# A change to a kernel

A Trainium2 kernel in raw Bass. Each change is traced through the code before it is run; then its result is given, and at the end why.

## The inputs

From the reference program:

~~~python
kernel_name = 'mk_cond_resid_d1_seqx_r4_1c5ae6'
~~~

The reference program's inputs, by name, type and shape:

~~~text
x: float32 [128, 64, 256]
cond_1024: float32 [128, 256]
L0_cond_w_q: float32 [256, 256]
L0_cond_b_q: float32 [256]
L0_cond_w_k: float32 [256, 256]
L0_cond_b_k: float32 [256]
L0_cond_w_v: float32 [256, 256]
L0_cond_b_v: float32 [256]
L0_cond_w_o: float32 [256, 256]
L0_cond_b_o: float32 [256]
L0_cond_w_f1: float32 [256, 1024]
L0_cond_b_f1: float32 [1024]
L0_cond_w_f2: float32 [1024, 256]
L0_cond_b_f2: float32 [256]
L0_cond_w_ada: float32 [256, 1536]
L0_cond_b_ada: float32 [1536]
~~~

## The kernel

This version passes the check below. Parts that the changes do not touch are left out, as marked.

~~~python
import math
from contextlib import ExitStack
import numpy as np
import concourse.bass as bass
from concourse import mybir
F32 = mybir.dt.float32
BF16 = mybir.dt.bfloat16
F16 = mybir.dt.float16
ALU = mybir.AluOpType
ACT = mybir.ActivationFunctionType
AX = mybir.AxisListType
P = 128
# ... lines 13 to 22 left out
def after(eng, sem, count):
    if isinstance(count, int) and count <= 0:
        return
    eng.wait_ge(sem, count)
def build(nc, x, cond, w_q, b_q, w_k, b_k, w_v, b_v, w_o, b_o, w_f1, b_f1, w_f2, b_f2, w_ada, b_ada, out):
    B, S, D = x.shape
# ... lines 29 to 31 left out
    C = D // P
    FC = FF // P
    TB = P // S
    T = B // TB
    HALF = T // 2
    RATIO = _beta(HD / 2, 0.5) / _beta(D / 2, 0.5)
    G = H // 2
    VW = HD + 1
    NF = 3 * H + 3
    SCALE = 1.0 / math.sqrt(HD)
    assert TB == 2 and C == 2 and H == 16 and HD == 16
    with ExitStack() as ctx:
        def sb(name, shape, dt=F32):
            return ctx.enter_context(nc.sbuf_tensor(name, shape, dt))
        def ps(name, shape):
            return ctx.enter_context(nc.psum_tensor(name, shape, F32))
        def sem(name):
            return ctx.enter_context(nc.semaphore(name))
        mod_dram = nc.dram_tensor("mod_rows", (B, 3 * D), F32).ap()
        mod2_dram = nc.dram_tensor("mod2_rows", (T // 2, TB, 2, 2 * D), F32).ap()
        gate2_dram = nc.dram_tensor("gate2_rows", (T // 2, TB, 2, D), F32).ap()
        x_all = sb("x_all", [P, T, D])
        g_all = sb("g_all", [P, T, D])
        flat = g_all[:, :, :].rearrange("p t d -> p (t d)")
        at = [0]
        def scratch(n):
            at[0] += n
            return flat[:, at[0] - n:at[0]]
        w1 = scratch(C * FF).rearrange("p (c n) -> p c n", c=C)
        w1T = scratch(FC * D).rearrange("p (c n) -> p c n", c=FC)
        w2 = scratch(FC * D).rearrange("p (c n) -> p c n", c=FC)
        b1rep = scratch(FC * P).rearrange("p (c n) -> p c n", c=FC)
        wada = scratch(C * 6 * D).rearrange("p (c n) -> p c n", c=C)
        bada = scratch(6 * D)[0:1, :]
        ada = scratch(6 * D)
        condr = scratch(D)
        condT = scratch(D).rearrange("p (c n) -> p c n", c=C)
        b1col = scratch(FC)
        b1row = scratch(P)[0:FC, :]
        wqkv = sb("wqkv", [P, C, 3 * D])
        wo = sb("wo", [P, C, D])
        wff = sb("wff", [P, C, 2 * D])
# ... lines 74 to 80 stand in the diff
        not_first = sb("not_first", [P, 2])
        bb = sb("bb", [P, 1])
        ident = sb("ident", [P, P])
        bn = sb("bn", [P, T, 6])
        arrays = sb("arrays", [P, 26, T])
        stats = sb("stats", [P, T, 4])
        mod = sb("mod", [P, 2, 2 * D])
        gate = sb("gate", [P, 2, D])
        lnx = sb("lnx", [P, D])
        t = sb("t", [P, D])
        tT = sb("tT", [P, 2, C, P])
        u = sb("u", [P, 2, 3 * D])
        usq = sb("usq", [P, 3 * D])
        ss_t = sb("ss_t", [P, 2])
        rt = sb("rt", [P, 2])
        ct = sb("ct", [P, 2])
        hs = sb("hs", [P, NF])
        lnh = sb("lnh", [P, NF])
        y0 = sb("y0", [P, NF])
        nw = sb("nw", [P, 4, NF])
        roots = sb("roots", [P, NF])
        rlim = sb("rlim", [P, 3])
# ... lines 103 to 110 left out
        oT = sb("oT", [P, 2, TB, S])
        z = sb("z", [P, D])
        st = sb("st", [P, 2, 4])
        junk = sb("junk", [P, 4, D], BF16)
# ... lines 115 to 120 left out
        fgs = ([u[:, :, :].rearrange("p a n -> p (a n)")[:, 2 * D * n:2 * D * n + 2 * D] for n in range(3)]
               + [usq[:, 0:2 * D], tT[:, :, :, :].rearrange("p a c n -> p (a c n)"),
                  wqkv[:, :, :].rearrange("p c n -> p (c n)")[:, 4 * D:6 * D],
                  v[:, :, :, :].rearrange("p a h n -> p (a h n)")[:, 0:2 * D], wo[:, :, :].rearrange("p c n -> p (c n)")])
        fgs = [b.rearrange("p (j d) -> p j d", j=2) for b in fgs]
        diags = [[(b[:, 0:P], b[:, P:2 * P]) for b in pair] for pair in (
            (z[:, :], o[:, :, :, :].rearrange("p b g d -> p (b g d)")),
            (oT[:, :, :, :].rearrange("p e b s -> p (e b s)"), bqkv[:, 2 * D:3 * D]))]
        xa = sb("xa", [P, 2, D])
        gates2 = (gate[:, :, :], bqkv[:, 0:2 * D].rearrange("p (j d) -> p j d", j=2))
# ... lines 131 to 137 left out
        t2T = qk4[:, :, :, :, :].rearrange("p a h r d -> p (a h r d)").bitcast(F32).rearrange(
            "p (k j c n) -> p k j c n", k=2, j=2, c=C)
# ... lines 140 to 160 left out
        p_oz = ps("p_oz", [P, 512])
# ... lines 162 to 165 left out
        w1_in = sem("w1_in"); w2_in = sem("w2_in"); b1_in = sem("b1_in")
        wqkv_in = sem("wqkv_in"); rows_in = sem("rows_in")
        x_in = [sem(f"x_in{k}") for k in range(8)]
        ident_made = sem("ident_made"); consts_made = sem("consts_made")
        condT_psum = sem("condT_psum"); condT_made = sem("condT_made")
        ada_psum = sem("ada_psum"); ada_made = sem("ada_made"); scale_plus = sem("scale_plus")
        mod_stored = sem("mod_stored"); ada_stored = sem("ada_stored")
        w1T_psum = sem("w1T_psum"); w1T_made = sem("w1T_made"); b1rep_made = sem("b1rep_made")
        ffw_psum = sem("ffw_psum"); ffw_made = sem("ffw_made"); ff_bias_made = sem("ff_bias_made")
        ones_set = sem("ones_set")
        bn_done = sem("bn_done")
        vec_step = sem("vec_step"); vec_asks = sem("vec_asks"); act_answers = sem("act_answers")
        mod_in = [sem(f"mod_in{k}") for k in range(2)]
        gate_in = [sem(f"gate_in{k}") for k in range(2)]
        ln_half = sem("ln_half"); t_ready = sem("t_ready"); t_squared = sem("t_squared")
        rt_ready = sem("rt_ready"); ln_rows = sem("ln_rows"); ct_ready = sem("ct_ready")
        tT_psum = sem("tT_psum"); tT_ready = sem("tT_ready")
        qkv_psum = sem("qkv_psum"); u_ready = sem("u_ready"); u_squared = sem("u_squared")
        heads_summed = sem("heads_summed"); rows_summed = sem("rows_summed"); roots_ready = sem("roots_ready"); rlim_ready = sem("rlim_ready")
        ln_taken = sem("ln_taken"); y0_ready = sem("y0_ready"); newton = sem("newton"); fac_ready = sem("fac_ready");
        qk_ready = sem("qk_ready"); high_ready = sem("high_ready"); low_ready = sem("low_ready"); again_ready = sem("again_ready"); v_ready = sem("v_ready")
        rows_begun = sem("rows_begun"); qkT_in = sem("qkT_in")
# ... lines 188 to 201 stand in the diff
        ff_psum = sem("ff_psum"); qf_ready = sem("qf_ready"); hh_ready = sem("hh_ready"); rh_ready = sem("rh_ready"); ch_ready = sem("ch_ready")
        ff_ready = sem("ff_ready"); fg_ready = sem("fg_ready")
        ff_squared = sem("ff_squared"); fg_squared = sem("fg_squared"); xf_summed = sem("xf_summed")
        rf_ready = sem("rf_ready"); fin_step = sem("fin_step"); th_ready = sem("th_ready")
        ina_ready = sem("ina_ready"); al2_ready = sem("al2_ready"); be2_ready = sem("be2_ready"); diag_ready = sem("diag_ready")
        be2_half = sem("be2_half"); out_psum = sem("out_psum"); out_ready = sem("out_ready"); out_stored = sem("out_stored"); tail_half = sem("tail_half"); tail_ready = sem("tail_ready")
        (MEAN, VAR, XX, R1, OMX, ALPHA, BETA, MEAN1, R2, XX1, OMX1, W0, W1_, W2_, W3, W4, W5, W6, W7, W8,
         W9, W10, W11, W12, W13, Y1, ZMEAN, ZVAR, COV, AA, AB2, BB) = range(32)
        VAR1 = Y0 = R1
        def row(k):
            if k >= 26:
                return bn[:, :, :].rearrange("p t k -> p (t k)")[:, (k - 26) * T:(k - 25) * T]
            return arrays[:, k, :]
        x_t = x.rearrange("(t b) s d -> (b s) t d", b=TB)
        out_t = out.rearrange("(t b) s d -> (b s) t d", b=TB)
        def bcast(vec, n):
            return vec.rearrange("(a n) -> a n", a=1).broadcast_to([P, n])
        def mod_row(i, b, lo, hi):
            return mod_dram[bass.ds(TB * i + b, 1), lo:hi].broadcast_to([S, hi - lo])
        def pair_row(dram, i, b):
            row_ = dram[bass.ds(i, 1), b, :, :].rearrange("a j n -> a (j n)")
            return row_.broadcast_to([S, row_.shape[-1]])
        L_A, L_B, L_C, L_D, L_E, L_H, L_L, L_G = 0, 1, 2, 3, 4, 5, 6, 7
        FIRST = 8
        M_A, M_Q, M_B, M_N, M_P, M_D, M_O = 0, 1, 2, 6, 7, 8, 9
        TURN = 8
# ... lines 228 to 238 left out
        def count(n):
            return min(n, T) if isinstance(n, int) else n
        def run_tiles(eng, slot):
            run_slots(eng, slot, FIRST, T, T + L_G)
# ... lines 243 to 245 left out
        def on(h, off, lag, items=T):
            return not isinstance(h, int) or 0 <= 2 * h + off - lag < items
        def at_start(h, off):
            return isinstance(h, int) and h == 0 and off == 0
        def on2(h, off, lag):
            return not isinstance(h, int) or 0 <= TURN * h + off - lag < HALF
        def on_sum(h, off, lag):
            return not isinstance(h, int) or 0 <= TURN * h + off - lag < HALF - TAIL
        def group_at(h, off, lag):
            if (off - lag) % GROUP or not on2(h, off, lag):
                return None
            return (TURN // GROUP) * h + (off - lag) // GROUP
        def parity(off, lag):
            return ((off - lag) % TURN) // GROUP
        block = ctx.enter_context(nc.Block())
        @block.sync
        def _(sp):
            sp.dma_start(condr, cond[:, :]).then_inc(cond_in, 16)
            sp.dma_start(wada, w_ada.rearrange("(c p) n -> p c n", p=P)).then_inc(wada_in, 16)
            sp.dma_start(bada, b_ada.rearrange("(a n) -> a n", a=1)).then_inc(bada_in, 16)
            for k in range(8):
                n = T // 8
                sp.dma_start(x_all[:, n * k:n * k + n, :], x_t[:, n * k:n * k + n, :]).then_inc(x_in[k], 16)
            for k, (w, b) in enumerate(((w_q, b_q), (w_k, b_k), (w_v, b_v))):
                sp.dma_start(wqkv[:, :, k * D:k * D + D], w.rearrange("(c p) n -> p c n", p=P)).then_inc(wqkv_in, 16)
# ... lines 271 to 277 stand in the diff
                if on(h, off, L_A):
                    i, k = 2 * h + off, off % 2
                    after(sp, t_ready, i - 1)
                    for b in range(TB):
                        sp.dma_start(mod[S * b:S * b + S, k, :], mod_row(i, b, 0, 2 * D)).then_inc(mod_in[k], 16)
                if on(h, off, L_H):
                    i, k = 2 * h + off - L_H, (off - L_H) % 2
                    sp.wait_ge(again_ready, 2 * i + 2)
                    after(sp, s_psum, i)
# ... lines 287 to 294 stand in the diff
            run_tiles(sp, slot)
            def slot2(h, off):
                if on2(h, off, M_A):
                    i, k = TURN * h + off - M_A, (off - M_A) % 2
                    after(sp, t2_ready, 2 * (i - 1))
                    for b in range(TB):
                        sp.dma_start(mods2[k][S * b:S * b + S, :, :].rearrange("p j n -> p (j n)"),
                                     pair_row(mod2_dram, i, b)).then_inc(mod2_in[k], 16)
                if on2(h, off, M_Q):
                    i, k = TURN * h + off - M_Q, (off - M_Q) % 2
                    after(sp, fg_ready, 2 * (i - 1))
                    for b in range(TB):
                        sp.dma_start(gates2[k][S * b:S * b + S, :, :].rearrange("p j n -> p (j n)"),
                                     pair_row(gate2_dram, i, b)).then_inc(gate2_in[k], 16)
                if on2(h, off, M_O):
                    i = TURN * h + off - M_O
                    if on_sum(h, off, M_O):
                        sp.wait_ge(out_ready, i + 1)
                    else:
                        sp.wait_ge(tail_ready, 2 * (i - (HALF - TAIL)) + 2)
                    sp.dma_start(out_t[:, bass.ds(2 * i, 2), :], x_all[:, bass.ds(2 * i, 2), :]).then_inc(out_stored, 16)
            sp.wait_ge(ada_stored, 64)
            sp.wait_ge(t_ready, T)
            sp.wait_ge(zg_ready, T)
            sp.wait_ge(u_ready, T)
            sp.wait_ge(o_psum, T)
            run_pairs(sp, slot2)
            sp.wait_ge(out_stored, 16 * HALF)
        @block.gpsimd
        def _(pool):
            pool.memset(ident[:, :], 0.0).then_inc(ident_made, 1)
            pool.wait_ge(ident_made, 1)
            pool.affine_select(out=ident[:, :], in_=ident[:, :], compare_op=ALU.not_equal, fill=1.0,
                               base=0, pattern=[[-1, P]], channel_multiplier=1).then_inc(ident_made, 1)
            pool.memset(c_fac[:, 0:2 * H], -0.5 * AM * QK_UP)
            pool.memset(c_fac[:, 2 * H:3 * H], -0.5 * AM / RATIO)
            pool.memset(c_fac[:, 3 * H:3 * H + 2], -0.5 * AM * RATIO * QK_UP)
            pool.memset(c_fac[:, 3 * H + 2:NF], -0.5 * AM)
            pool.memset(c_lim[:, 0:2], RATIO * QK_UP)
            pool.memset(c_lim[:, 2:3], 1.0)
            pool.memset(c_three[:, :], 3.0)
            pool.memset(c_mhalf[:, :], -0.5)
# ... lines 337 to 342 stand in the diff
                pool.wait_ge(t_squared, i + 1)
                after(pool, ct_ready, i - 1)
                pool.tensor_tensor(rt[:, k:k + 1], ss_t[:, k:k + 1], c_mhalf[:, 0:1], ALU.pow).then_inc(rt_ready, 1)
            def head_roots(i):
                pool.wait_ge(y0_ready, i + 1)
                pool.wait_ge(rows_summed, i + 1)
                after(pool, roots_ready, i)
                pool.tensor_tensor(nw[:, 0, :], y0[:, :], y0[:, :], ALU.mult).then_inc(newton, 1)
                pool.wait_ge(newton, 4 * i + 1)
                pool.tensor_tensor(nw[:, 1, :], nw[:, 0, :], hs[:, :], ALU.mult).then_inc(newton, 1)
                pool.wait_ge(newton, 4 * i + 2)
                pool.tensor_tensor(nw[:, 2, :], nw[:, 1, :], c_three[:, :], ALU.subtract).then_inc(newton, 1)
                pool.wait_ge(newton, 4 * i + 3)
                pool.tensor_tensor(nw[:, 3, :], nw[:, 2, :], y0[:, :], ALU.mult).then_inc(newton, 1)
                pool.wait_ge(newton, 4 * i + 4)
                after(pool, fac_ready, i)
                pool.tensor_tensor(roots[:, :], nw[:, 3, :], c_fac[:, :], ALU.mult).then_inc(roots_ready, 1)
            def scale_v(i, k):
                pool.wait_ge(fac_ready, i + 1)
                pool.wait_ge(ones_set, 1)
                after(pool, o_psum, i - 1)
                pool.tensor_tensor(v[:, k, :, 0:HD], u[:, k, 2 * D:3 * D].rearrange("p (h d) -> p h d", d=HD),
                                   fac[:, 2 * H:3 * H].unsqueeze(2).broadcast_to([P, H, HD]), ALU.mult).then_inc(v_ready, 1)
            def low_parts(i, k):
# ... lines 367 to 371 left out
                pool.tensor_tensor(low, qk[:, :].rearrange("p (a h d) -> p a h d", a=2, d=HD), big[:, :, :, 0, :],
                                   ALU.subtract).then_inc(low_ready, 1)
            def keep_stats(i, k):
                pool.wait_ge(z_squared, i + 1)
                pool.wait_ge(zg_squared, i + 1)
                pool.wait_ge(xg_summed, i + 1)
                pool.tensor_copy(stats[:, bass.ds(i, 1), :].rearrange("p a n -> p (a n)"), st[:, k, :]).then_inc(stats_kept, 1)
            def slot(h, off):
                if on(h, off, L_C):
                    token_root(2 * h + off - L_C, (off - L_C) % 2)
                if on(h, off, L_E):
                    low_parts(2 * h + off - L_E, (off - L_E) % 2)
                    scale_v(2 * h + off - L_E, (off - L_E) % 2)
                if on(h, off, L_D):
                    head_roots(2 * h + off - L_D)
                if on(h, off, L_G):
                    keep_stats(2 * h + off - L_G, (off - L_G) % 2)
# ... lines 389 to 433 left out
        def _(act):
# ... lines 435 to 443 left out
            act.activation(ada[:, 4 * D:6 * D], p_oz[:, :], ACT.Copy).then_inc(ada_made, 1)
# ... lines 445 to 469 left out
            for m in range(C):
# ... lines 471 to 473 left out
            act.activation(bias_left[0:3, OUT_COLS], p_oz[0:3, 0:D], ACT.Copy).then_inc(ffw_made, 1)
            act.activation(bias_left[0:3, :].rearrange("p (b n) -> p b n", n=P)[:, NORM_COLS, :],
                           p_oz[0:3, D:2 * D].rearrange("p (b n) -> p b n", n=P), ACT.Copy, scale=2.0).then_inc(ffw_made, 1)
# ... lines 477 to 480 left out
            def evac_oT(i):
                act.wait_ge(oT_psum, i + 1)
                after(act, z_psum, i)
                act.activation(oT[:, :, :, :].rearrange("p e b s -> p b e s"), p_oz[:, 0:D].rearrange("p (b e s) -> p b e s", b=TB, e=2),
                               ACT.Copy).then_inc(oT_ready, 1)
            def evac_tT(i, k):
                act.wait_ge(tT_psum, i + 1)
                after(act, qkv_psum, i - 1)
                act.activation(tT[:, k, :, :].rearrange("p c n -> p (c n)"), p_t[:, 0:D], ACT.Copy).then_inc(tT_ready, 1)
            def square_u(i, k):
                act.wait_ge(u_ready, i + 1)
                after(act, heads_summed, i)
                act.activation(usq[:, :], u[:, k, :], ACT.Square).then_inc(u_squared, 1)
            def square_t(i, k):
                act.wait_ge(t_ready, i + 1)
                after(act, rt_ready, i - 1)
                after(act, t_squared, i)
                act.activation(junk[:, 0, :], t[:, :], ACT.Square, accum_out=ss_t[:, k:k + 1]).then_inc(t_squared, 1)
            def inverse_norms(i):
                act.wait_ge(rows_summed, i + 1)
                after(act, y0_ready, i)
                act.activation(lnh[:, :], hs[:, :], ACT.Ln, bias=c_tiny[:, 0:1]).then_inc(ln_taken, 1)
                act.wait_ge(ln_taken, i + 1)
# ... lines 504 to 513 stand in the diff
                act.activation(junk[:, 2, :], g_all[:, bass.ds(i, 1), :].rearrange("p a d -> p (a d)"),
                               ACT.Square, accum_out=st[:, k, 3:4]).then_inc(zg_squared, 1)
            def exp_scores(i):
                act.wait_ge(s_psum, i + 1)
                after(act, o_psum, i)
                act.activation(pT[:, :, :, :].rearrange("p e g n -> p (e g n)"), p_s[:, :],
                               ACT.Exp, scale=SCALE / (QK_UP * QK_UP)).then_inc(p_ready, 1)
            def slot(h, off):
                if on(h, off, L_D):
                    square_u(2 * h + off - L_D, (off - L_D) % 2)
                if on(h, off, L_B):
                    evac_tT(2 * h + off - L_B, (off - L_B) % 2)
                if on(h, off, L_G):
                    square_z(2 * h + off - L_G, (off - L_G) % 2)
                if on(h, off, L_E):
                    high_parts(2 * h + off - L_E, (off - L_E) % 2)
                if on(h, off, L_A):
                    square_t(2 * h + off - L_A, (off - L_A) % 2)
                if on(h, off, L_D):
                    inverse_norms(2 * h + off - L_D)
                if on(h, off, L_L):
                    evac_oT(2 * h + off - L_L)
                if on(h, off, L_H):
                    exp_scores(2 * h + off - L_H)
                if on(h, off, L_G):
                    square_zg(2 * h + off - L_G, (off - L_G) % 2)
# ... lines 540 to 555 left out
            def square_t2(i, j, k):
# ... lines 557 to 560 left out
                act.activation(junk2[:, 0, j, :], t2[:, k, j, :], ACT.Square, accum_out=ss2[:, j:j + 1]).then_inc(t2_squared, 1)
# ... lines 562 to 570 left out
            def square_ff(i, j, q, col):
# ... lines 572 to 574 left out
                act.activation(junk2[:, 1, j, :], ff[:, j, :], ACT.Square, accum_out=fst[:, q, 0, col + j:col + j + 1]).then_inc(ff_squared, 1)
            def square_fg(i, j, r, q, col):
# ... lines 577 to 579 left out
                act.activation(junk2[:, 2, j, :], fgs[r][:, j, :], ACT.Square, accum_out=fst[:, q, 1, col + j:col + j + 1]).then_inc(fg_squared, 1)
# ... lines 581 to 583 left out
            def diagonals(i, k, q, col, g):
# ... lines 585 to 587 left out
                for j in range(2):
                    for n, fac2 in enumerate((al2, be2)):
                        act.activation(diags[k][j][n], ident[:, :], ACT.Copy, scale=fac2[:, q, col + j:col + j + 1]).then_inc(diag_ready, 1)
# ... lines 591 to 623 left out
        def _(pe):
            pe.wait_ge(ident_made, 2)
            pe.wait_ge(cond_in, 16)
            for c in range(C):
                pe.transpose(p_t[:, c * P:c * P + P], condr[:, c * P:c * P + P], ident[:, :])
            pe.wait_ge(b1_in, 16)
            pe.transpose(p_t[:, D:D + FC], b1row, ident[0:FC, 0:FC]).then_inc(condT_psum, 1)
            pe.wait_ge(w1_in, 16)
            for k in range(FC // 2):
                after(pe, w1T_made, k - 1)
                for m in range(4):
                    fc, c = 2 * k + m // 2, m % 2
                    mm = pe.transpose(s_bank[2 + k % 2][:, m * P:m * P + P], w1[:, c, fc * P:fc * P + P], ident[:, :])
                mm.then_inc(w1T_psum, 1)
# ... lines 638 to 642 left out
            for n, bank in enumerate((p_qkv[:, 0:512], p_qkv[:, 512:1024], p_oz[:, :])):
                for c in range(C):
                    pe.matmul(bank, condT[:, c, :], wada[:, c, n * 512:n * 512 + 512], start=c == 0, stop=False)
                mm = pe.matmul(bank, one_row, bada[:, n * 512:n * 512 + 512], start=False, stop=True)
            mm.then_inc(ada_psum, 1)
            pe.wait_ge(w1T_made, FC // 2)
            pe.wait_ge(w2_in, 16)
            pe.wait_ge(b1rep_made, 2)
            pe.wait_ge(ada_made, 2)
            def inner_sum(dst, lhs, rhs):
                for fc in range(FC):
                    mm = pe.matmul(dst, lhs(fc), rhs(fc), start=fc == 0, stop=fc == FC - 1)
                return mm
            for m in range(C):
                w1Tm = lambda fc: w1T[:, fc, m * P:m * P + P]
                inner_sum(p_s[:, m * 512:m * 512 + D], w1Tm, lambda fc: w2[:, fc, :])
                inner_sum(s_bank[2 + m][:, m * P:D], w1Tm, lambda fc: w1T[:, fc, m * P:D])
            inner_sum(p_oz[:, 0:D], lambda fc: b1rep[:, fc, :], lambda fc: w2[:, fc, :])
            inner_sum(p_oz[:, D:2 * D], lambda fc: b1rep[:, fc, :], lambda fc: w1T[:, fc, :])
            inner_sum(p_t[:, 2:3], lambda fc: b1rep[:, fc, :], lambda fc: b1col[:, fc:fc + 1]).then_inc(ffw_psum, 1)
            pe.wait_ge(ffw_made, 1)
            pe.wait_ge(wqkv_in, 96)
            pe.wait_ge(rows_in, 64)
            def transpose_t(i):
                pe.wait_ge(t_ready, i + 1)
                after(pe, tT_ready, i)
                for c in range(C):
                    mm = pe.transpose(p_t[:, c * P:c * P + P], t[:, c * P:c * P + P], ident[:, :])
# ... lines 671 to 685 stand in the diff
                after(pe, p_ready, i)
            def scores(i):
                for g in range(G):
                    for e in range(2):
                        rows = slice(64 * e, 64 * e + 64)
                        for b in range(TB):
                            tok = slice(S * b, S * b + S)
                            col = 512 * e + S * g
                            mm = pe.matmul(p_s[tok, col:col + S], qkT[rows, 1, g, tok], qkT[rows, 0, g, tok], start=True, stop=True,
                                           skip_group_check=True)
                mm.then_inc(s_psum, 1)
            def qkv(i, k, a):
                if a == 0:
                    pe.wait_ge(tT_ready, i + 1)
                    after(pe, u_ready, i)
                for c in range(C):
                    mm = pe.matmul(p_qkv[:, a * D:a * D + D], tT[:, k, c, :], wqkv[:, c, a * D:a * D + D], start=c == 0, stop=c == C - 1)
                return mm
            def attend(i, k):
                pe.wait_ge(p_ready, i + 1)
                pe.wait_ge(v_ready, i + 1)
                after(pe, o_ready, i)
                pe.sem_inc(attend_begun, 1)
                for g in range(G):
                    for b in range(TB):
                        keys = slice(S * b, S * b + S)
                        for e in range(2):
                            col = 512 * b + g * VW
                            mm = pe.matmul(p_o[S * e:S * e + S, col:col + VW], pT[keys, e, g, :], v[keys, k, 2 * g + e, :],
                                           start=True, stop=True, skip_group_check=True)
                mm.then_inc(o_psum, 1)
            def slot(h, off):
                if isinstance(h, int) and 2 * h + off == 2:
                    pe.wait_ge(ffw_made, 8)
                if on(h, off, L_B):
                    transpose_t(2 * h + off - L_B)
                if on(h, off, L_C):
# ... lines 723 to 725 left out
                if on(h, off, L_L):
                    attend(2 * h + off - L_L, (off - L_L) % 2)
                if on(h, off, L_C):
                    qkv(i, k, 2).then_inc(qkv_psum, 1)
                if on(h, off, L_L):
                    output_waits(2 * h + off - L_L)
                if on(h, off, L_H):
                    scores_wait(2 * h + off - L_H)
                if on(h, off, L_L):
                    transpose_o(2 * h + off - L_L)
                if on(h, off, L_H):
                    scores(2 * h + off - L_H)
                if on(h, off, L_L):
                    project_o(2 * h + off - L_L)
            run_tiles(pe, slot)
            def transpose_t2(i, k):
                pe.wait_ge(t2s_ready, 2 * i + 2)
                after(pe, t2T_ready, i)
                for m in range(4):
                    mm = pe.transpose(p_t[:, m * P:m * P + P], t2s[:, k, m // 2, (m % 2) * P:(m % 2) * P + P], ident[:, :])
                mm.then_inc(t2T_psum, 1)
            def inner_start(i, k):
                after(pe, qf_ready, 2 * (i - 1))
                after(pe, ff_ready, 2 * (i - 1))
                for j in range(2):
                    pe.matmul((p_qkv, p_s)[k][:, 512 * j:512 * j + 512], ones16[:, :], ff_bias[:, :], start=True, stop=False)
            def inner(i, j, k):
                pe.wait_ge(t2T_ready, i + 1)
                for c in range(C):
                    mm = pe.matmul((p_qkv, p_s)[k][:, 512 * j + c * P:512 * j + 512], t2T[:, k, j, c, :], wff[:, c, c * P:2 * D],
                                   start=False, stop=c == C - 1)
                mm.then_inc(ff_psum, 1)
            def add_up(i, k, r):
# ... lines 759 to 761 left out
                for j in range(2):
                    acc = s_bank[2 + k][:, j * D:j * D + D]
                    xt, x1 = (big[:, bass.ds(2 * i + j, 1), :].rearrange("p a d -> p (a d)") for big in (x_all, g_all))
                    pe.matmul(acc, ident[:, :], xt, start=True, stop=False)
                    pe.matmul(acc, diags[k][j][0], x1, start=False, stop=False)
                    mm = pe.matmul(acc, diags[k][j][1], fgs[r][:, j, :], start=False, stop=True)
                mm.then_inc(out_psum, 1)
# ... lines 769 to 782 left out
        def _(dve):
# ... lines 784 to 788 left out
            dve.tensor_copy(b1rep, b1col.unsqueeze(2).broadcast_to([P, FC, P])).then_inc(b1rep_made, 1)
# ... lines 790 to 792 left out
            n = T // 8
# ... lines 794 to 838 left out
            def log_map_norm(var):
                take()
                stt(W8, W8, 0.5, W4, ALU.mult, ALU.mult)
                tt(W10, W10, W8, ALU.subtract)
# ... lines 843 to 851 left out
            def tile_of(big, i):
                return big[:, bass.ds(i, 1), :].rearrange("p a d -> p (a d)")
            def modulate(i, k, half):
                dve.wait_ge(mod_in[k], 32 * half + 32)
                after(dve, t_ready, i)
                dve.scalar_tensor_tensor(out=lnx[:, :], in0=tile_of(x_all, i), scalar=arrays[:, MEAN, bass.ds(i, 1)],
                                         in1=mod[:, k, D:2 * D], op0=ALU.subtract, op1=ALU.mult).then_inc(ln_half, 1)
            dve.wait_ge(bn_done, T)
            part = lambda k: bn[:, :, k]
            add = lambda dst, a, b, f: step(dve.tensor_tensor(row(dst), a, b, f))
            add(MEAN, part(1), part(4), ALU.add)
            ts(MEAN, MEAN, 0.5, ALU.mult)
            add(W0, part(1), part(4), ALU.subtract)
            add(W1_, part(2), part(5), ALU.add)
            tt(W0, W0, W0, ALU.mult)
            stt(W13, W0, D / 4.0, W1_, ALU.mult, ALU.add)
            tt(W1_, MEAN, MEAN, ALU.mult)
            stt(XX, W1_, float(D), W13, ALU.mult, ALU.add)
            ts(W0, XX, EPS2, ALU.max)
            ask()
            ts(VAR, W13, 1.0 / D, ALU.mult)
            ts(OMX, XX, -1.0, ALU.mult, 1.0, ALU.add)
            log_map_argument()
            log_map_series()
            log_map_norm(VAR)
            modulate(0, 0, 0)
            scale_of_norm(R1)
            dve.wait_ge(wqkv_in, 96)
            dve.wait_ge(rows_in, 64)
            dve.wait_ge(ones_set, 1)
            dve.wait_ge(mod_stored, 16)
            dve.wait_ge(ada_stored, 64)
# ... lines 884 to 900 stand in the diff
                after(dve, tT_psum, i)
                after(dve, t_squared, i)
                dve.scalar_tensor_tensor(out=t[:, :], in0=lnx[:, :], scalar=arrays[:, R1, bass.ds(i, 1)],
                                         in1=mod[:, k, 0:D], op0=ALU.mult, op1=ALU.add).then_inc(t_ready, 1)
            def clip_t(i, k):
                dve.wait_ge(rt_ready, i + 1)
                after(dve, u_ready, i - 1)
                dve.tensor_scalar(ct[:, k:k + 1], rt[:, k:k + 1], AM, 1.0, ALU.mult, ALU.min).then_inc(ct_ready, 1)
            def project(i, k):
                dve.wait_ge(qkv_psum, i + 1)
                dve.wait_ge(ct_ready, i + 1)
                after(dve, qk_ready, 2 * i - 2)
                after(dve, v_ready, i - 1)
                after(dve, u_squared, i - 1)
                dve.scalar_tensor_tensor(out=u[:, k, :], in0=p_qkv[:, 0:3 * D], scalar=ct[:, k:k + 1],
                                         in1=bqkv[:, :], op0=ALU.mult, op1=ALU.add).then_inc(u_ready, 1)
            def sum_squares(i):
                dve.wait_ge(u_squared, i + 1)
                after(dve, roots_ready, i)
                dve.tensor_reduce(hs[:, 0:3 * H], usq[:, :].rearrange("p (a d) -> p a d", d=HD), AX.X, ALU.add).then_inc(heads_summed, 1)
            def sum_rows(i):
                dve.wait_ge(heads_summed, i + 1)
                dve.tensor_reduce(hs[:, 3 * H:NF], hs[:, 0:3 * H].rearrange("p (a h) -> p a h", h=H), AX.X, ALU.add).then_inc(rows_summed, 1)
            def softmax_sums(i):
                dve.wait_ge(o_psum, i + 1)
                after(dve, o_ready, i)
                dve.reciprocal(rden[:, :, :], p_oh[:, :, :, HD]).then_inc(rden_ready, 1)
            def normalise(i):
                dve.wait_ge(rden_ready, i + 1)
# ... lines 930 to 945 stand in the diff
                after(dve, xg_summed, i)
                dve.scalar_tensor_tensor(out=junk[:, 3, :], in0=tile_of(x_all, i), scalar=1.0, in1=tile_of(g_all, i),
                                         op0=ALU.mult, op1=ALU.mult, accum_out=st[:, k, 2:3]).then_inc(xg_summed, 1)
            def limit(i):
                dve.wait_ge(roots_ready, i + 1)
                after(dve, fac_ready, i)
                dve.tensor_tensor(rlim[:, :], roots[:, 3 * H:NF], c_lim[:, :], ALU.min).then_inc(rlim_ready, 1)
            def factors(i):
                dve.wait_ge(rlim_ready, i + 1)
                after(dve, qk_ready, 2 * i)
                after(dve, v_ready, i)
                dve.tensor_tensor(fac[:, :].rearrange("p (a h) -> p a h", a=3),
                                  roots[:, 0:3 * H].rearrange("p (a h) -> p a h", a=3),
                                  rlim[:, :].unsqueeze(2).broadcast_to([P, 3, H]), ALU.min).then_inc(fac_ready, 1)
            def scale_qk(i, k):
                dve.wait_ge(fac_ready, i + 1)
                after(dve, low_ready, i)
                for a in range(2):
                    part = slice(a * D, a * D + D)
                    dve.tensor_tensor(qk[:, part].rearrange("p (h d) -> p h d", d=HD), u[:, k, part].rearrange("p (h d) -> p h d", d=HD),
                                      fac[:, a * H:a * H + H].unsqueeze(2).broadcast_to([P, H, HD]), ALU.mult).then_inc(qk_ready, 1)
            def repeat_parts(i, k):
# ... lines 968 to 972 left out
                dve.tensor_copy(k4[:, :, 1, :, :], k4[:, :, 0, :, :]).then_inc(again_ready, 1)
            def slot(h, off):
                if on(h, off, L_E):
                    limit(2 * h + off - L_E)
                if on(h, off, L_A) and not at_start(h, off):
                    modulate(2 * h + off - L_A, (off - L_A) % 2, h + (off - L_A) // 2)
                if on(h, off, L_E):
                    factors(2 * h + off - L_E)
                    scale_qk(2 * h + off - L_E, (off - L_E) % 2)
                if on(h, off, L_A):
                    shift_t(2 * h + off - L_A, (off - L_A) % 2)
                if on(h, off, L_D):
                    sum_squares(2 * h + off - L_D)
                    sum_rows(2 * h + off - L_D)
                if on(h, off, L_L):
                    softmax_sums(2 * h + off - L_L)
                if on(h, off, L_C):
                    clip_t(2 * h + off - L_C, (off - L_C) % 2)
                if on(h, off, L_L):
                    normalise(2 * h + off - L_L)
                if on(h, off, L_E):
                    repeat_parts(2 * h + off - L_E, (off - L_E) % 2)
# ... lines 995 to 1006 stand in the diff
                n = 2 * i + j
                dve.wait_ge(xa_ready, n + 1)
                g = tile_of(g_all, n)
                dve.scalar_tensor_tensor(out=g, in0=g, scalar=arrays[:, BETA, bass.ds(n, 1)], in1=xa[:, j, :],
                                         op0=ALU.mult, op1=ALU.add).then_inc(x1_ready, 1)
            def scale_t2(i, j, k, half):
                n = 2 * i + j
                dve.wait_ge(mod2_in[k], 32 * half + 32)
                dve.wait_ge(x1_ready, n + 1)
                after(dve, t2_ready, n - 1)
                dve.scalar_tensor_tensor(out=lnx2[j][:, :], in0=tile_of(g_all, n), scalar=arrays[:, MEAN1, bass.ds(n, 1)],
                                         in1=mods2[k][:, j, D:2 * D], op0=ALU.subtract, op1=ALU.mult).then_inc(ln2_half, 1)
            dve.wait_ge(stats_kept, T)
            sm = lambda k: stats[:, :, k]
            step(dve.tensor_scalar(row(W0), sm(0), EPS2, None, ALU.max))
            ask()
            step(dve.tensor_scalar(row(ZMEAN), sm(1), 1.0 / D, None, ALU.mult))
            tt(ZVAR, ZMEAN, ZMEAN, ALU.mult)
            step(dve.scalar_tensor_tensor(out=row(ZVAR), in0=sm(3), scalar=1.0 / D, in1=row(ZVAR), op0=ALU.mult, op1=ALU.subtract))
            take_rsq(W4)
            ts(W4, W4, AM, ALU.mult, 1.0, ALU.min)
# ... lines 1028 to 1032 left out
            step(dve.scalar_tensor_tensor(out=row(COV), in0=sm(2), scalar=1.0 / D, in1=row(COV), op0=ALU.mult, op1=ALU.subtract))
# ... lines 1034 to 1085 left out
            def inner_square(i, j, k):
# ... lines 1087 to 1090 left out
                dve.scalar_tensor_tensor(out=junk2[:, 3, j, :].rearrange("p (b n) -> p b n", n=P), in0=(p_qkv, p_s)[k][:, 512 * j:512 * j + 512].rearrange("p (b n) -> p b n", n=P)[:, NORM_COLS, :],
                                         scalar=1.0, in1=t2s[:, k, j, :].rearrange("p (b n) -> p b n", n=P), op0=ALU.mult, op1=ALU.mult,
                                         accum_out=qf[:, j:j + 1]).then_inc(qf_ready, 1)
# ... lines 1094 to 1108 left out
            def gate_mlp(i, j, k, r, half):
                n = 2 * i + j
                dve.wait_ge(ff_ready, n + 1)
                dve.wait_ge(gate2_in[k], 32 * half + 32)
                after(dve, out_psum, i - (TURN - 1))
                dve.tensor_tensor(fgs[r][:, j, :], ff[:, j, :], gates2[k][:, j, :], ALU.mult).then_inc(fg_ready, 1)
            def dot_x1(i, j, r, q, col):
# ... lines 1116 to 1118 left out
                dve.scalar_tensor_tensor(out=junk[:, j, :], in0=tile_of(g_all, n), scalar=1.0, in1=fgs[r][:, j, :],
                                         op0=ALU.mult, op1=ALU.mult, accum_out=fst[:, q, 2, col + j:col + j + 1]).then_inc(xf_summed, 1)
# ... lines 1121 to 1157 left out
            def tail_sums(i):
# ... lines 1159 to 1161 left out
                for j in range(2):
                    n, half_sum = 2 * i + j, 2 * (i - (HALF - TAIL)) + j
                    dve.scalar_tensor_tensor(out=tile_of(g_all, n), in0=tile_of(g_all, n), scalar=al2[:, q, col + j:col + j + 1],
                                             in1=tile_of(x_all, n), op0=ALU.mult, op1=ALU.add).then_inc(tail_half, 1)
                    dve.wait_ge(tail_half, half_sum + 1)
                    dve.scalar_tensor_tensor(out=tile_of(x_all, n), in0=fgs[r][:, j, :], scalar=be2[:, q, col + j:col + j + 1],
                                             in1=tile_of(g_all, n), op0=ALU.mult, op1=ALU.add).then_inc(tail_ready, 1)
            def slot2(h, off):
# ... lines 1170 to 1179 left out
                if on2(h, off, M_A):
                    i, k = slots - M_A, (off - M_A) % 2
                    half = (TURN // 2) * h + (off - M_A) // 2
# ... lines 1183 to 1185 left out
                    for j in range(2):
                        if not at_start(h, off):
                            scale_t2(i, j, k, half)
# ... lines 1189 to 1192 left out
                if on2(h, off, M_B):
                    i, k, r = slots - M_B, (off - M_B) % 2, (off - M_B) % TURN
                    half = (TURN // 2) * h + (off - M_B) // 2
# ... lines 1196 to 1199 left out
                    for j in range(2):
                        gate_mlp(i, j, k, r, half)
# ... lines 1202 to 1208 left out
_WEIGHTS = ["w_q", "b_q", "w_k", "b_k", "w_v", "b_v", "w_o", "b_o", "w_f1", "b_f1", "w_f2", "b_f2", "w_ada", "b_ada"]
# ... lines 1210 to 1223 left out
~~~

## The check

Each version is built for the chip and then run in the instruction-level simulator with its race detector on. The run must end, and the outputs must be finite and agree with the reference within bounds. A version can fail by a data race, a semaphore race, a deadlock, NaN or inf, wrong values, a read of memory that it has not written, or a refusal by the build. The simulator fills memory that was never written with NaN and refuses most reads of bytes that still belong to an earlier tile. The race detector takes semaphore waits and drains, with what follows from them, as order. Queue order serves between TensorE's matmuls and transposes, except in the row-tile case below; on another engine it does not order a compute instruction's write after an earlier compute instruction's read, whatever the distance. It also counts as data races, when nothing orders them, two engines on one PSUM bank and 32-partition quadrant, reads included; two matmuls from different row tiles of one tiling mode into one bank and quadrant; and two Pool instructions in which different Q7 cores both read or both write the same 16 partitions, the cores being counted from each operand's start partition. A wait on an engine's compute instruction covers its earlier compute instructions. Most reads of SBUF or PSUM bytes last written under another tensor's name are refused, padding included.

## Change 1, to the kernel above

~~~diff
--- before.py
+++ after.py
@@ -74,7 +74,8 @@
         OUT_COLS = slice(P, P + D)
         NORM_COLS = slice(0, 4, 3)
         bqkv = sb("bqkv", [P, 3 * D])
-        bo = sb("bo", [P, D])
+        bo3 = sb("bo3", [P, D], BF16)
+        bo_left = g_all[0:3, T - 5, :]
         b2 = sb("b2", [P, D])
         ff_bias = sb("ff_bias", [P, 2 * D], BF16)
         ones16 = sb("ones16", [P, P], BF16)
@@ -188,14 +189,14 @@
         s_psum = sem("s_psum"); p_ready = sem("p_ready")
         attend_begun = sem("attend_begun"); o_psum = sem("o_psum"); rden_ready = sem("rden_ready"); o_ready = sem("o_ready")
         oT_psum = sem("oT_psum"); oT_ready = sem("oT_ready")
-        z_psum = sem("z_psum"); z_ready = sem("z_ready"); zg_ready = sem("zg_ready")
+        z_psum = sem("z_psum"); zg_ready = sem("zg_ready")
         xg_summed = sem("xg_summed"); z_squared = sem("z_squared"); zg_squared = sem("zg_squared")
         stats_kept = sem("stats_kept")
         factors_made = sem("factors_made"); alpha_made = sem("alpha_made"); sums_made = sem("sums_made")
         moment_step = sem("moment_step")
         mod2_in = [sem(f"mod2_in{k}") for k in range(2)]
         gate2_in = [sem(f"gate2_in{k}") for k in range(2)]
-        bias_cleared = sem("bias_cleared"); bias_part = sem("bias_part")
+        bias_cleared = sem("bias_cleared"); bo_part = sem("bo_part"); bo3_ready = sem("bo3_ready"); bias_part = sem("bias_part")
         xa_ready = sem("xa_ready"); x1_ready = sem("x1_ready"); ln2_half = sem("ln2_half")
         t2_ready = sem("t2_ready"); t2_squared = sem("t2_squared"); rt2_ready = sem("rt2_ready"); ct2_ready = sem("ct2_ready")
         t2s_ready = sem("t2s_ready"); t2T_psum = sem("t2T_psum"); t2T_ready = sem("t2T_ready")
@@ -271,7 +272,7 @@
                 sp.dma_start(bqkv[:, k * D:k * D + D], bcast(b, D)).then_inc(wqkv_in, 16)
             for e in range(2):
                 sp.dma_start(wo[:, e, :], w_o.rearrange("(g e d) n -> e g d n", e=2, d=HD)[e]).then_inc(rows_in, 16)
-            sp.dma_start(bo[:, :], bcast(b_o, D)).then_inc(rows_in, 16)
+            sp.dma_start(bo_left, b_o.rearrange("(a n) -> a n", a=1).broadcast_to([3, D])).then_inc(rows_in, 16)
             sp.dma_start(b2[:, :], bcast(b_f2, D)).then_inc(rows_in, 16)
             sp.wait_ge(mod_stored, 16)
             def slot(h, off):
@@ -287,8 +288,8 @@
                     sp.sem_inc(rows_begun, 1)
                     sp.dma_start(qkT[:, :, :, :].rearrange("p a g n -> p (a g) n"),
                                  qk4s[k].rearrange("p a h r d -> p (a h r d)"), transpose=True).then_inc(qkT_in, 16)
-                if on(h, off, L_L):
-                    i, k = 2 * h + off - L_L, (off - L_L) % 2
+                if on(h, off, L_H):
+                    i, k = 2 * h + off - L_H, (off - L_H) % 2
                     after(sp, zg_ready, i - 1)
                     for b in range(TB):
                         sp.dma_start(gate[S * b:S * b + S, k, :], mod_row(i, b, 2 * D, 3 * D)).then_inc(gate_in[k], 16)
@@ -337,6 +338,7 @@
             pool.memset(c_tiny[:, :], LN_TINY).then_inc(consts_made, 1)
             pool.memset(ff_bias[:, :], 0.0).then_inc(bias_cleared, 1)
             pool.memset(ones16[:, :], 1.0).then_inc(bias_cleared, 1)
+            pool.memset(bo3[:, :], 0.0).then_inc(bias_cleared, 1)
             pool.wait_ge(consts_made, 1)
             pool.memset(v[:, :, :, :], 1.0).then_inc(ones_set, 1)
             def token_root(i, k):
@@ -504,10 +506,10 @@
                 after(act, roots_ready, i)
                 act.activation(y0[:, :], lnh[:, :], ACT.Exp, scale=-0.5).then_inc(y0_ready, 1)
             def square_z(i, k):
-                act.wait_ge(z_ready, i + 1)
+                act.wait_ge(z_psum, i + 1)
                 after(act, stats_kept, i - 1)
                 after(act, z_squared, i)
-                act.activation(junk[:, 1, :], z[:, :], ACT.Square, accum_out=st[:, k, 0:1]).then_inc(z_squared, 1)
+                act.activation(junk[:, 1, :], p_oz[:, D:2 * D], ACT.Square, accum_out=st[:, k, 0:1]).then_inc(z_squared, 1)
             def square_zg(i, k):
                 act.wait_ge(zg_ready, i + 1)
                 after(act, zg_squared, i)
@@ -671,15 +673,18 @@
                 mm.then_inc(tT_psum, 1)
             def output_waits(i):
                 pe.wait_ge(o_ready, i + 1)
-                after(pe, z_ready, i)
+                after(pe, z_squared, i)
+                after(pe, zg_ready, i)
             def transpose_o(i):
                 for b in range(TB):
                     mm = pe.transpose(p_oz[:, b * P:b * P + P], o[:, b, :, :].rearrange("p g d -> p (g d)"), ident[:, :])
                 mm.then_inc(oT_psum, 1)
             def project_o(i):
+                pe.wait_ge(bo3_ready, 1)
+                pe.matmul(p_oz[:, D:2 * D], ones16[:, :], bo3[:, :], start=True, stop=False)
                 pe.wait_ge(oT_ready, i + 1)
                 for c in range(C):
-                    mm = pe.matmul(p_oz[:, 0:D], oT[:, c, :, :].rearrange("p b s -> p (b s)"), wo[:, c, :], start=c == 0, stop=c == C - 1)
+                    mm = pe.matmul(p_oz[:, D:2 * D], oT[:, c, :, :].rearrange("p b s -> p (b s)"), wo[:, c, :], start=False, stop=c == C - 1)
                 mm.then_inc(z_psum, 1)
             def scores_wait(i):
                 pe.wait_ge(qkT_in, 16 * i + 16)
@@ -884,17 +889,12 @@
             def split_ff_bias():
                 bias, left = ff_bias[0:3, :], bias_left[0:3, :]
                 dve.wait_ge(ffw_made, 8)
-                dve.tensor_scalar(not_first[:, 0:1], ident[:, 0:1], 1.0, None, ALU.subtract).then_inc(bias_part, 1)
-                dve.wait_ge(bias_part, 1)
-                dve.tensor_tensor(not_first[:, 1:2], not_first[:, 0:1], ident[:, 1:2], ALU.add).then_inc(bias_part, 1)
-                dve.wait_ge(bias_cleared, 2)
-                dve.wait_ge(bias_part, 2)
                 for n in range(2):
                     dve.tensor_copy(bias, left).then_inc(bias_part, 1)
-                    dve.wait_ge(bias_part, 2 * n + 3)
+                    dve.wait_ge(bias_part, 2 * n + 1)
                     dve.scalar_tensor_tensor(out=left, in0=bias, scalar=not_first[0:3, n:n + 1], in1=left,
                                              op0=ALU.mult, op1=ALU.add).then_inc(bias_part, 1)
-                    dve.wait_ge(bias_part, 2 * n + 4)
+                    dve.wait_ge(bias_part, 2 * n + 2)
                 dve.tensor_copy(bias, left).then_inc(ff_bias_made, 1)
             def shift_t(i, k):
                 dve.wait_ge(ln_half, i + 1)
@@ -930,16 +930,24 @@
                 after(dve, oT_psum, i)
                 dve.tensor_tensor(o[:, :, :, :], p_oh[:, :, :, 0:HD],
                                   rden[:, :, :].unsqueeze(3).broadcast_to([P, TB, G, HD]), ALU.mult).then_inc(o_ready, 1)
-            def add_bo(i):
+            def split_bo():
+                dve.wait_ge(bias_cleared, 3)
+                dve.tensor_scalar(not_first[:, 0:1], ident[:, 0:1], 1.0, None, ALU.subtract).then_inc(bo_part, 1)
+                dve.wait_ge(bo_part, 1)
+                dve.tensor_tensor(not_first[:, 1:2], not_first[:, 0:1], ident[:, 1:2], ALU.add).then_inc(bo_part, 1)
+                dve.wait_ge(bo_part, 2)
+                for n in range(2):
+                    dve.tensor_copy(bo3[0:3, :], bo_left).then_inc(bo_part, 1)
+                    dve.wait_ge(bo_part, 2 * n + 3)
+                    dve.scalar_tensor_tensor(out=bo_left, in0=bo3[0:3, :], scalar=not_first[0:3, n:n + 1], in1=bo_left,
+                                             op0=ALU.mult, op1=ALU.add).then_inc(bo_part, 1)
+                    dve.wait_ge(bo_part, 2 * n + 4)
+                dve.tensor_copy(bo3[0:3, :], bo_left).then_inc(bo3_ready, 1)
+            def gate_z(i, k, half):
                 dve.wait_ge(z_psum, i + 1)
-                after(dve, z_squared, i)
-                after(dve, zg_ready, i)
-                dve.tensor_tensor(z[:, :], p_oz[:, 0:D], bo[:, :], ALU.add).then_inc(z_ready, 1)
-            def gate_z(i, k, half):
-                dve.wait_ge(z_ready, i + 1)
                 dve.wait_ge(gate_in[k], 32 * half + 32)
                 after(dve, stats_kept, i - 1)
-                dve.scalar_tensor_tensor(out=tile_of(g_all, i), in0=z[:, :], scalar=1.0, in1=gate[:, k, :],
+                dve.scalar_tensor_tensor(out=tile_of(g_all, i), in0=p_oz[:, D:2 * D], scalar=1.0, in1=gate[:, k, :],
                                          op0=ALU.mult, op1=ALU.mult, accum_out=st[:, k, 1:2]).then_inc(zg_ready, 1)
             def dot_x(i, k):
                 dve.wait_ge(zg_ready, i + 1)
@@ -995,12 +1003,13 @@
                 if on(h, off, L_C):
                     project(2 * h + off - L_C, (off - L_C) % 2)
                 if on(h, off, L_G):
-                    gate_z(2 * h + off - L_G, (off - L_G) % 2, h + (off - L_G) // 2)
                     dot_x(2 * h + off - L_G, (off - L_G) % 2)
+                if s == 3:
+                    split_bo()
                 if isinstance(h, int) and 2 * h + off == T + L_L - 1:
                     split_ff_bias()
                 if on(h, off, L_L):
-                    add_bo(2 * h + off - L_L)
+                    gate_z(2 * h + off - L_L, (off - L_L) % 2, h + (off - L_L) // 2)
             for s in range(T + L_G):
                 slot(s // 2, s % 2)
             def first_sum(i, j):
~~~

### Trace

1. The hunks, in order.
- `bo` (fp32) becomes `bo3` [128, D] bf16; `bo_left` is a view of `g_all[0:3, T-5, :]`.
- Semaphore `z_ready` is removed; `bo_part` and `bo3_ready` are added.
- The `b_o` DMA writes `bo_left` (3 partitions), still `rows_in` += 16.
- The `gate` DMA moves from lag L_L = 6 to L_H = 5.
- Pool clears `bo3`; `bias_cleared` reaches 3.
- `square_z` waits on `z_psum` and reads `p_oz[:, D:2D]` instead of `z`.
- `output_waits` waits on `z_squared` and `zg_ready`. `project_o` opens with a bias matmul `ones16` x `bo3` and writes `p_oz[:, D:2D]`.
- `split_ff_bias` loses the making of `not_first` and the `bias_cleared` wait; the `bias_part` counts are renumbered.
- `add_bo` is replaced by `split_bo`; `gate_z` waits on `z_psum` and reads `p_oz[:, D:2D]`.
- DVE slot: `gate_z` moves to lag L_L, and `split_bo` is called `if s == 3`.

2. Sizes. The asserts give C = 2, so D = 256; TB = 2, S = 64. `p_oz` is [128, 512] fp32, 2 KiB a partition, the size of one bank; its address is not printed. Columns 0:256 take the transposes, columns 256:512 now take z.

3. Does `s` exist inside `slot`? The DVE function runs `for s in range(T + L_G): slot(s // 2, s % 2)`, and `slot` is nested in that function, so `s` is a closure variable set before each call. `split_bo` is emitted once, in slot 3.

4. `bo_left`. It lies in `g_all`, under that tensor's name. The DMA writes it, and DVE has passed `dve.wait_ge(rows_in, 64)` before the loop: two `wo` loads, `bo_left` and `b2`, 4 x 16 = 64. Does it overlap the `scratch` region? That needs T and FF, and FF is in lines left out. The later write of tile T-5 is `gate_z(T-5)` in slot T+1; it waits `z_psum`, which follows `pe.wait_ge(bo3_ready, 1)`, which follows the last read of `bo_left`. That wait closes the write after read.

5. `split_bo` counts. The two `not_first` ops give `bo_part` 1 and 2. n = 0: copy gives 3, wait 3; update gives 4, wait 4. n = 1: 5 and 6. Each step waits for the one before. `not_first[0:3, 0]` is (0, -1, -1) and column 1 is (0, 0, -1), so row 0 keeps bf16(b), row 1 the first residual, row 2 the second. Rows 3 to 127 of `bo3` are zero by the memset, covered by `bias_cleared >= 3`. The ones matmul sums the three rows to b at near fp32 accuracy. All operands start at partition 0. The read of `ident` follows Pool's writes, since the wait on `bias_cleared` covers Pool's earlier instructions.

6. `split_ff_bias`. `bias_part` runs 1, 2, 3, 4 against waits 2n+1 and 2n+2: they match. It stands in slot T+5, after `split_bo`, whose waits on `bias_cleared` 3 and `bo_part` 2 DVE has already passed; these replace the removed ones.

7. The accumulation in `project_o`. `start=True` on the bias matmul clears the written-bits of the whole bank, not the data, as the Trainium skill (PSUM — Partial Sum Buffer) states; the transposed data in columns 0:256 stays. The two later matmuls with `start=False` add on columns whose bits the bias matmul set. The next tile's transposes come after the group has ended. The arithmetic holds.

8. Who else is on the bank during the bias matmul? Tile 0, slot 6, PE issues: `transpose_o(0)` with `oT_psum` -> 1; `scores(1)`; then `project_o(0)`: `pe.wait_ge(bo3_ready, 1)`, the matmul into `p_oz[:, D:2 * D]`, and only afterwards `pe.wait_ge(oT_ready, i + 1)`. ACT's `evac_oT(0)` waits `oT_psum >= 1` and `after(act, z_psum, 0)`, which emits nothing, then reads `p_oz[:, 0:D]` on all 128 partitions and raises `oT_ready`.

9. Is the bias matmul of tile 0 ordered with that read? PE's waits before it: `o_ready >= 1`, `qkT_in >= 32`, `p_ready >= 1`, `bo3_ready >= 1`, and the earlier ones of the slot. `p_ready` 1 comes from `exp_scores(0)` in ACT slot 5, before `evac_oT(0)` in slot 6. `qkT_in` 32 follows `again_ready` 4, from DVE slot 5. `o_ready` 1 is `normalise(0)` in DVE slot 6; DVE's waits on ACT there (`u_squared` for `square_u(3)`) point to instructions ahead of `evac_oT` in ACT's slot. `u_ready >= 4` is DVE slot 5. None follows `evac_oT(0)`. In the other direction, `evac_oT(0)` waits only on the transposes, which precede the bias matmul; nothing makes it wait for that matmul. A TensorE write and a ScalarE read thus stand unordered on one bank and all four quadrants. The same page warns that disjoint columns in one bank and quadrant still collide. The old code had every matmul of `project_o` behind the `oT_ready` wait. The pattern repeats for each tile i up to T-1.

10. The two readers of z. `gate_z(0)` ends DVE slot 6: it waits `z_psum >= 1`, `gate_in[0] >= 32`, and `stats_kept >= -1` (nothing). `square_z(0)` is in ACT slot 7: it waits `z_psum >= 1` only. ACT's wait before it in slot 7 is `u_ready >= 5` and `heads_summed >= 4`; `project(4)` and `sum_squares(3)` sit in DVE slot 6 ahead of `gate_z(0)`. `evac_tT(6)` waits `tT_psum >= 7`, which follows `t_ready >= 7`, `shift_t(6)` in DVE slot 6, also ahead. DVE does not wait on `z_squared`. So ScalarE and VectorE both read the bank of `p_oz` with nothing between them, and the check counts reads against reads. This is a second conflict, later than that of step 9.

11. Reuse of the bank. `transpose_o(i)` follows `z_squared >= i` and `zg_ready >= i`, so both readers of tile i-1 are done. For i = 1: `square_z(0)` is third in ACT slot 7 and needs PE slot 6, through `evac_tT(6)` the head of PE slot 7, and through `square_u(4)` `project(4)` and `sum_squares(3)` in DVE slot 6; no cycle forms.

12. The gate DMA. In SP slot 5, i = 0 loads `gate[:, 0]`; `gate_in[0]` reaches 32, and `gate_z(0)` has half = 3 + (0-6)//2 = 0, wait 32. For i = 1: slot 7, h = 3, off = 1, half = 3 + (-5)//2 = 0, k = 1. For i = 2, SP slot 7 waits `zg_ready >= 1`, raised in DVE slot 6: it closes the overwrite of slot k = 0 and does not block.

13. Weighing. Counts, values and the bias split hold, and the traced waits form no cycle. Two PSUM bank conflicts remain, both absent of any ordering on every schedule. First met is the bias matmul into `p_oz[:, D:2D]` against `evac_oT(0)` in slot 6; the pair `gate_z`/`square_z` follows. The race detector is expected to report a data race on the bank of `p_oz`.

Verdict before the run: it fails with a data race (chance of passing: 4 in 100).

### Result

The version failed with a data race.

~~~text
PsumBankConflict: PSUM bank conflict (core 0): PE WRITE(p_oz) and the earlier Activation READ(p_oz) both use PSUM bank 3, partitions 0-31, and nothing orders them: the earlier instruction is Activation instruction #57 and engine PE is only synchronized with Activation instructions through #51.
Prior Instruction I-1237 : ACT Activation wait:S[oT_psum]>=1 out=[dt.float32@oT_set:[[256, 128], [64, 2], [128, 2], [1, 64]]] in=[dt.float32@p_oz_set:[[512, 128], [1, 256]], 0, 1, 0] func=ActivationFunctionType.Copy  update:S[oT_ready]++1
Current Instruction I-3182 :  PE Matmult wait:S[bo3_ready]>=1 out=[dt.float32@p_oz_set+256:[[512, 128], [1, 256]]] in=[dt.bfloat16@bo3_set:[[256, 128], [1, 256]], dt.bfloat16@ones16_set:[[128, 128], [1, 128]]] start_tensor_calc=True stop_tensor_calc=False tile_size=(128, 128) tile_position=(0, 0) 
~~~

## Trying a fix

Step 9: the PE WRITE waiting on `bo3_ready` is the bias matmul; Activation #57, the READ behind `oT_psum`, is `evac_oT`, while PE covers only #51. The `oT_ready` wait must precede the write. Step 10's `square_z`/`gate_z` pair needs order too: `zg_ready` supplies it.

~~~diff
--- before.py
+++ after.py
@@ -508,4 +508,5 @@
             def square_z(i, k):
                 act.wait_ge(z_psum, i + 1)
+                act.wait_ge(zg_ready, i + 1)
                 after(act, stats_kept, i - 1)
                 after(act, z_squared, i)
@@ -682,6 +683,6 @@
             def project_o(i):
                 pe.wait_ge(bo3_ready, 1)
+                pe.wait_ge(oT_ready, i + 1)
                 pe.matmul(p_oz[:, D:2 * D], ones16[:, :], bo3[:, :], start=True, stop=False)
-                pe.wait_ge(oT_ready, i + 1)
                 for c in range(C):
                     mm = pe.matmul(p_oz[:, D:2 * D], oT[:, c, :, :].rearrange("p b s -> p (b s)"), wo[:, c, :], start=False, stop=c == C - 1)
~~~

`oT_ready` puts the whole accumulation group after the ScalarE read, and `zg_ready` puts `square_z(i)` after `gate_z(i)`. The latter ends DVE slot i+6, while `square_z(i)` stands in ACT slot i+7, so no cycle shows. The counts are one per tile and unchanged. The remaining risk is the address of `bo_left` or `bias_left`, which rests on lines left out; it weighs little. Chance of passing: 88 in 100.

The patched version passed the check.

The run confirms that the two waits together clear the check without a deadlock; neither hunk was tried alone, and the patched version was not run on a chip. The patch cures the fault. It gives up the overlap of the bias matmul with `evac_oT` and of `square_z` with `gate_z`. In `square_z` the old wait on `z_psum` could go, since `zg_ready` follows `gate_z`'s own wait on it.

## Why change 1 failed

The rule comes from the Trainium skill (PSUM — Partial Sum Buffer): two engines must be kept apart by bank and quadrant, even on disjoint columns. On a chip an overlap raises `PSUM_COLLISION` and the reader mostly gets wrong data. Before the change, `pe.wait_ge(oT_ready, i + 1)` stood ahead of every matmul of `project_o`, and `square_z` read `z` in SBUF.

The trace in hindsight. Steps 8 and 9 decided it, and both hold. Step 2 left the bank open; the message gives it. The conflict of step 10 was never reported by a run: the patched version closes it with the wait on `zg_ready`, and whether it fails alone is not run. The pass bears out step 3's closure variable and shows that in the simulator `bo_left` does no harm where it lies. Step 9's list of earlier waits rested partly on left-out lines of the TensorE slot and of `repeat_parts`; the message's account of what PE is synchronized with confirms its conclusion.

To carry over. When a matmul is added or moved ahead of an existing wait, or a second engine starts to read a PSUM tile, list every engine that touches that bank and quadrant, whatever the columns, and find the wait that orders each pair, reads against reads included.
